# A change to a kernel

A Trainium2 kernel in raw Bass. Each change is traced through the code before it is run; then its result is given, and at the end why.

## The kernel

This version passes the check below. Parts that the changes do not touch are left out, as marked.

~~~python
import math
from contextlib import ExitStack
import concourse.bass as bass
from concourse import mybir
P = 128
F32 = mybir.dt.float32
F32R = mybir.dt.float32r
I32 = mybir.dt.int32
U32 = mybir.dt.uint32
ALU = mybir.AluOpType
ACT = mybir.ActivationFunctionType
AX = mybir.AxisListType
EPS = 1e-5
def flamingo_kernel(nc, x, ctxT, g_xattn, g_ffn, wqT, wkT, wvT, woT, w1_chunks, b1_cols, sW2, packs, sb2,
                    gW, gb, ident, masks, picks, consts, out):
    B, S, D = x.shape
    KP = ctxT.shape[1] // B
    KV = KP - 1
    H, DK = 16, 8
    HQ = 4
    HG = H // HQ
    GR = HQ * DK
    KS = 3 * GR
    KT = KS + HQ
    QIN, KIN = 4 * 16, 3 * 16
    GB = 4
    NG = B // GB
    GT = GB * S
    GK = GB * KP
    EP = gW.shape[1]
    E = EP - 1
    NCH = w1_chunks.shape[1]
    CR, CS = 2, 4
    K = 3
    SCALE = float(DK) ** -0.5
    HALF = NG // 2
    BT = HALF * GT
    BLK = 256
    BC = BLK // P
    NB = BT * K // BLK + E - 1
    NU = 2 * NB
    NW = -(-NB // 3)
    NX = NY = 4
    AREA = 4096
    SPARE = (E - 1) * AREA + BT + 2 * BLK
    HALF_ROWS = (E + 1) * AREA
    WPK = packs.shape[2]
    VP = 64
    ROUTE = 13
    PIECES = -(-NCH // 4)
    TABLE_AT = HALF * GB + 9
    xd = nc.dram_tensor("rows_by_expert", [2 * HALF_ROWS, D], F32)
    qd = nc.dram_tensor("q_split", [2, P, 2, GT], F32)
    kd = nc.dram_tensor("k_split", [2, P, 2, HQ * GK], F32)
    yd = [nc.dram_tensor(f"outs_by_block{h}", [NB * BLK, D], F32) for h in range(2)]
    with ExitStack() as ctx:
        def sb(name, shape, dt=F32):
            return ctx.enter_context(nc.sbuf_tensor(name, shape, dt))
        def sem(name):
            return ctx.enter_context(nc.semaphore(name))
# ... lines 61 to 72 left out
        after = con[:, 0:P]
# ... lines 74 to 77 left out
        before = con[:, at + 3 * E:at + 4 * E]
# ... lines 79 to 157 left out
        GBACK = GB * K * D
# ... lines 159 to 163 left out
        psum = ctx.enter_context(nc.psum_tensor("psum", [P, 8, 512], F32))
# ... lines 165 to 180 left out
        w_raw_next = [sem(f"w_raw{r}_next") for r in range(2)]
        rows_in = [sem(f"rows{r}_in") for r in range(NX)]
        pack_in = [sem(f"pack{r}_in") for r in range(NX)]
        rows_out = [sem(f"rows{r}_out") for r in range(NY)]
        back_in = [sem(f"back{j}_in") for j in range(NG - 1)]
        last_in = [sem(f"last{k}_in") for k in range(K)]
# ... lines 187 to 239 left out
        x2_hi_ready = sem("x2_hi_ready")
        x2_lo_ready = sem("x2_lo_ready")
        lg_done = sem("lg_done")
        soft_exp = sem("soft_exp")
        route_step = sem("route_step")
        rank_done = sem("rank_done")
# ... lines 246 to 280 left out
        MOE_IN = 6 * 16
        def front_bank(g, j):
            return psum[:, (5, 6, 7, 4)[j] if g == 0 else j if g == 1 else 5, :]
        def rank_ps(r):
            return psum[:, 6 if r < NG - 2 else 5, 256:256 + GB * EP]
        def logit_ps(r):
            return psum[:, 6 if r < NG - 2 else 5, 320:320 + GB * EP]
        table_ps = psum[:, 5, 384:512]
        def loads_of(g):
            return g // 2 + g % 2
        @block.sync
        def _(sp):
            def load_x(g):
                sp.dma_start(x_all[:, g * GB:(g + 1) * GB, :], x[g * GB:(g + 1) * GB, :, :].rearrange("b t d -> t b d")).then_inc(x_in[g], 16)
            def load_ctx(g):
                if g >= 2:
                    sp.wait_ge(v_done, g - 1)
                sp.dma_start(ctx_buf[:, g % 2, :], ctxT[:, g * GK:(g + 1) * GK]).then_inc(ctx_in[g % 2], 16)
# ... lines 299 to 306 left out
            def first_k(b):
                sp.wait_ge(k_sent, 16)
                for r, m in enumerate((0, 0, 1)):
                    sp.dma_start(k_heads[r * GR:(r + 1) * GR, 0, :, b].bitcast(F32).rearrange("p g h k -> p g (h k)"),
                                 kd[0].rearrange("(g p) m c -> m p g c", g=HG)[m, :, :, b * HQ * KP:(b + 1) * HQ * KP]).then_inc(k0_in[b], 16)
# ... lines 312 to 326 left out
            def zero_q(g, done):
                ends = P if g < 2 else KT
                sp.dma_start(q_stack[KS:ends, g % 2].bitcast(F32).rearrange("p g (b s) -> p (g b) s", b=GB), zero_rows[KS:ends, :].bitcast(F32).unsqueeze(1).broadcast_to([ends - KS, HG * GB, S])
                             ).then_inc(done, 16)
            def first_q(b):
                sp.wait_ge(q_sent, 16)
                for r, m in enumerate((0, 1, 0)):
                    sp.dma_start(q_stack[r * GR:(r + 1) * GR, 0, :, b * S:(b + 1) * S].bitcast(F32), qd[0].rearrange("(g p) m t -> m p g t", g=HG)[m, :, :, b * S:(b + 1) * S]
                                 ).then_inc(q0_in[b], 16)
# ... lines 336 to 343 left out
            def load_w1(p):
                ends = min(p * 4 + 4, NCH)
                sp.dma_start(w_raw[:, p % 2, 0:ends - p * 4, :], w1_chunks[:, p * 4:ends, :]).then_inc(w_raw_in[p % 2], 16)
            def pad_rows(h, e):
                row = sp.value_load(pad_row[0:1, h * E + e:h * E + e + 1], min_val=0, max_val=2 * HALF_ROWS - BLK)
                sp.dma_start(xd[bass.ds(row, BLK), :].rearrange("(p c) d -> p (c d)", c=BC), zeros[:, 0:BC * D]).then_inc(pads_in[h], 16)
# ... lines 350 to 412 left out
            for t in range(B):
# ... lines 414 to 427 left out
                if t == 27 or t == 29:
                    sp.wait_ge(pads_ready, 1)
                    for e in range(E // 2) if t == 27 else range(E // 2, E):
                        pad_rows(0, e)
            for u in range(NX):
                load_rows(u)
                load_pack(u)
            def store_rows(u):
                half, v = divmod(u, NB)
                sp.wait_ge(y_ready, u + 1)
                sp.dma_start(yd[half][v * BLK:(v + 1) * BLK, :].rearrange("(p c) d -> p c d", c=BC), y_rows[u % NY]).then_inc(rows_out[u % NY], 16)
# ... lines 439 to 453 left out
        def _(pool):
# ... lines 455 to 464 left out
            def pow1(g):
                pool.wait_ge(ln1_step, 3 * g + 3)
                if g >= 1:
                    pool.wait_ge(xn_ready, g * GB)
                nc.gpsimd.tensor_tensor(rstd1[:], var1[:], half_pow[:], ALU.pow).then_inc(ln1_rstd, 1)
            def pow2(r):
                pool.wait_ge(ln2_step, 2 * r + 2)
                if r >= 1:
                    pool.wait_ge(xn2_ready, r * GB)
                nc.gpsimd.tensor_tensor(rstd2[:], var2[:], half_pow[:], ALU.pow).then_inc(ln2_rstd, 1)
# ... lines 475 to 544 left out
            def pow_logits(r):
                pool.wait_ge(route_step, r * ROUTE + 4)
                nc.gpsimd.tensor_tensor(expd[:], euler[:].unsqueeze(2).broadcast_to([P, GB, E + K]), shifted[:], ALU.pow).then_inc(soft_exp, 1)
            later = [(NG - 3, m) for m in range(1, GB * K)] + [(r, m) for r in (NG - 2, NG - 1) for m in range(GB * K)]
# ... lines 549 to 567 left out
        def _(act):
            def lead_k(g):
                act.wait_ge(k_done, g + 1)
                if g >= 1:
                    act.wait_ge(k_masks_done, g)
                nc.scalar.activation(k_parts[:, 0, :], front_bank(g, 0)[:, 0:GK], ACT.Copy).then_inc(k_hi_ready, 1)
            def xT_leaves(g):
                act.wait_ge(xT_done, g + 1)
                nc.scalar.activation(xnT[:], front_bank(g, 1), ACT.Copy).then_inc(xT_out, 1)
            def lead_q(g):
                act.wait_ge(q_done, g + 1)
                if g >= 1:
                    act.wait_ge(q_sent, g * 16)
                nc.scalar.activation(q_parts[:, 0, :], front_bank(g, 2), ACT.Copy).then_inc(q_hi_ready, 1)
# ... lines 582 to 588 left out
            def apply2(r, first, end):
                act.wait_ge(shift2_ready, r + 1)
                for b in range(first, end):
                    ins = nc.scalar.activation(xn2_all[:, r * GB + b, :], x_all[:, r * GB + b, :], ACT.Identity, bias=shift2[:, b:b + 1], scale=rstd2[:, b:b + 1])
                ins.then_inc(xn2_ready, end - first)
            def lead_x2(r):
                act.wait_ge(x2T_done, r + 1)
                nc.scalar.activation(x2_hi[:], psum[:, 5, :], ACT.Copy).then_inc(x2_hi_ready, 1)
            def exp_logits(r):
                act.wait_ge(route_step, r * ROUTE + 4)
                nc.scalar.activation(expd[:], shifted[:], ACT.Exp).then_inc(soft_exp, 1)
            def max_rows(n):
                act.wait_ge(mT_done, n + 1)
                b, u = n % GB, n // GB % 2
                nc.scalar.activation(q_stack[KS:KT, u, :, b * S:(b + 1) * S], m_ps.rearrange("h (g s) -> h g s", g=HG), ACT.Copy).then_inc(m_ready, 1)
# ... lines 604 to 610 left out
            def oT_leaves(n):
                act.wait_ge(av_done, n + 1)
                if n >= 2:
                    act.wait_ge(t1_done, n - 1)
                nc.scalar.activation(oT[:, n % 2, :], a_ps[:, 0:2 * S], ACT.Copy).then_inc(oT_ready, 1)
            def onT_leaves(n):
                act.wait_ge(t2_done, n + 1)
                if n >= 2:
                    act.wait_ge(wo_done, n - 1)
                nc.scalar.activation(onT[:, n % 2, :], onT_ps, ACT.Copy).then_inc(onT_ready, 1)
            def lead_w1(p):
                chunks = slice(p * 4, min(p * 4 + 4, NCH))
                act.wait_ge(w_raw_in[p % 2] if p < 2 else w_raw_next[p % 2], max(p // 2, 1) * 16)
                nc.scalar.activation(w1[:, 0, chunks, :], w_raw[:, p % 2, 0:chunks.stop - p * 4, :], ACT.Copy).then_inc(w1_lead, 1)
            act.wait_ge(w_in, 6 * 16)
            nc.scalar.activation(ident_r[:], ident_sb[:], ACT.Copy).then_inc(id_ready, 1)
            lead_k(0)
            apply1(0, 0, GB)
            xT_leaves(0)
            lead_q(0)
            lead_k(1)
            act.wait_ge(picks_in, 16)
            nc.scalar.activation(k_heads[KS:P, 1].rearrange("p g b h k -> p g (b h k)"), picks_raw.unsqueeze(1).broadcast_to([P - KS, HG, HQ * GK]),
                                 ACT.Copy).then_inc(picks_ready[1], 1)
            apply1(1, 0, GB)
            xT_leaves(1)
            lead_q(1)
            act.wait_ge(gate_in, 32)
            nc.scalar.activation(tanh_g[:], gates[:], ACT.Tanh).then_inc(tanh_done, 1)
            for t in range(B):
                g, o = divmod(t, GB)
                ahead = g + 2 < NG
                max_rows(t)
                if t >= 2:
                    onT_leaves(t - 2)
                if o == 1 and ahead:
                    xT_leaves(g + 2)
                exps(t, 0)
                exps(t, 1)
                if t >= 1:
                    oT_leaves(t - 1)
                if o == 0 and ahead:
                    apply1(g + 2, 0, 2)
                if o == 3 and 1 <= g < NG:
                    apply2(g - 1, 2, GB)
                exps(t, 2)
                exps(t, 3)
                if o == 0 and ahead:
                    apply1(g + 2, 2, GB)
                if o == 1 and ahead:
                    lead_q(g + 2)
                if o == 1 and g >= 2:
                    exp_logits(g - 2)
                if o == 2 and ahead:
                    lead_k(g + 2)
                if o == 2 and 1 <= g < NG:
                    apply2(g - 1, 0, 2)
                if o == 3 and g >= 1:
                    lead_x2(g - 1)
                if t % 3 == 2 and t // 3 < PIECES:
                    lead_w1(t // 3)
            def lead_rows(u):
                act.wait_ge(turned, u + 1)
                if u >= 2:
                    act.wait_ge(l1_done, (u - 1) * CR)
                nc.scalar.activation(xs_hi[u % 2], psum[:, u % 2, 0:BLK], ACT.Copy).then_inc(xs_hi_ready, 1)
            def gelu(u):
                if u >= 2:
                    act.wait_ge(l2_done, u - 1)
                act.wait_ge(pack_in[u % NX], (u // NX + 1) * 16)
                for c in range(CR):
                    act.wait_ge(l1_done, u * CR + c + 1)
                    nc.scalar.activation(hid[u % 2][:, c, :], psum[:, 2 + c, 0:BLK], ACT.Gelu,
                                         bias=pack_now[u % NX][:, WPK - CR + c:WPK - CR + c + 1]).then_inc(gelu_done, 1)
            def pad_rows(h, e):
                row = act.value_load(pad_row[0:1, h * E + e:h * E + e + 1], min_val=0, max_val=2 * HALF_ROWS - BLK)
                act.dma_start(xd[bass.ds(row, BLK), :].rearrange("(p c) d -> p (c d)", c=BC), zeros[:, 0:BC * D]).then_inc(pads_in[h], 16)
            act.wait_ge(tanh_done, 1)
            nc.scalar.activation(gelu_probe[:], tanh_g[:], ACT.Gelu)
            lead_rows(0)
            lead_rows(1)
            onT_leaves(B - 2)
            oT_leaves(B - 1)
            for u in range(NU):
                gelu(u)
                if u == 0:
                    onT_leaves(B - 1)
                if 3 <= u < 5:
                    apply2(NG - 1, (u - 3) * 2, (u - 2) * 2)
                if u == 6:
                    lead_x2(NG - 1)
                if u == 19:
                    act.wait_ge(pads_ready, 2)
                if 19 <= u < 19 + E:
                    pad_rows(1, u - 19)
                if u + 2 < NU:
                    lead_rows(u + 2)
            def lead_shared(j):
                act.wait_ge(s_turned, j + 1)
                if j >= 2:
                    act.wait_ge(s_l1, (j - 1) * CS)
                nc.scalar.activation(s_hi[j % 2], psum[:, j % 2, :], ACT.Copy).then_inc(s_hi_ready, 1)
            def gelu_shared(j):
                if j >= 2:
                    act.wait_ge(s_l2, j - 1)
                elif j == 1:
                    act.wait_ge(l2_done, NU)
                    for r in range(NY):
                        act.wait_ge(rows_out[r], 16 * len(range(r, NU, NY)))
                for c in range(CS):
                    act.wait_ge(s_l1, j * CS + c + 1)
                    nc.scalar.activation(hid_s[j % 2][:, c, :], psum[:, (2, 3, 5, 7)[c], :], ACT.Gelu, bias=b1c[:, c:c + 1]).then_inc(s_gelu, 1)
            lead_shared(0)
            lead_shared(1)
            for j in range(NG):
                gelu_shared(j)
                if j + 2 < NG:
                    lead_shared(j + 2)
        @block.vector
        def _(dve):
            def tile(n):
                return x_all[:, n, :]
            def stats1_of(g):
                dve.wait_ge(x_in[g], 16)
                for b in range(GB):
                    ins = nc.vector.bn_stats(stats1[:, b, :], tile(g * GB + b))
                ins.then_inc(ln1_step, 1)
            def var1_of(g):
                dve.wait_ge(ln1_step, 3 * g + 1)
                for b in range(GB):
                    ins = nc.vector.bn_aggr(mv1[:, b, :], stats1[:, b, :])
                ins.then_inc(ln1_step, 1)
                dve.wait_ge(ln1_step, 3 * g + 2)
                nc.vector.tensor_scalar(var1[:], mv1[:, :, 1:2].rearrange("p b a -> p (b a)"), EPS, None, ALU.add).then_inc(ln1_step, 1)
            def shift1_of(g):
                dve.wait_ge(ln1_rstd, g + 1)
                if g >= 1:
                    dve.wait_ge(xn_ready, g * GB)
                nc.vector.scalar_tensor_tensor(shift1[:], mv1[:, :, 0:1].rearrange("p b a -> p (b a)"), -1.0, rstd1[:], ALU.mult, ALU.mult).then_inc(shift1_ready, 1)
            def trail_k(g):
                dve.wait_ge(k_hi_ready, g + 1)
                nc.vector.tensor_tensor(k_parts[:, 1, :], front_bank(g, 0)[:, 0:GK], k_parts[:, 0, :].bitcast(F32), ALU.subtract).then_inc(k_lo_ready, 1)
            def trail_q(g):
                dve.wait_ge(q_hi_ready, g + 1)
                nc.vector.tensor_tensor(q_parts[:, 1, :], front_bank(g, 2), q_parts[:, 0, :].bitcast(F32), ALU.subtract).then_inc(q_lo_ready, 1)
            def v_leaves(g):
                dve.wait_ge(v_done, g + 1)
                if g >= 2:
                    dve.wait_ge(av_done, (g - 1) * GB)
                nc.vector.tensor_copy(v_pad[0:KV, g % 2, :].rearrange("k (h c) -> k h c", c=VP // 2)[:, :, 0:DK],
                                      front_bank(g, 3)[0:KV, :].rearrange("k (h d) -> k h d", d=DK)).then_inc(v_out, 1)
            def maxima(n, hg):
                if hg == 0 and n >= 2:
                    dve.wait_ge(mT_done, n - 1)
                dve.wait_ge(s_done, n * HG + hg + 1)
                nc.vector.tensor_reduce(max_cols[:, n % 2, hg * HQ:(hg + 1) * HQ],
                                        s_ps[hg % 2][:, 0:HQ * KP].rearrange("q (h k) -> q h k", h=HQ), AX.X, ALU.max).then_inc(max_done, 1)
            def invert(n):
                dve.wait_ge(t1_done, n + 1)
                nc.vector.reciprocal(r_den[:], t_heads[:, :, 2 * DK:2 * DK + 2]).then_inc(r_ready, 1)
            def normalise(n):
                dve.wait_ge(r_ready, n + 1)
                if n >= 2:
                    dve.wait_ge(t2_done, n - 1)
                nc.vector.tensor_tensor(on[:, n % 2, :].rearrange("q (s h d) -> q s h d", h=2, d=DK),
                                        t_heads[:, :, 0:2 * DK].rearrange("q s (h d) -> q s h d", d=DK),
                                        r_den[:].unsqueeze(3).broadcast_to([P, H // 2, 2, DK]), ALU.mult).then_inc(on_ready, 1)
            def residual(n):
                dve.wait_ge(wo_done, n + 1)
                nc.vector.scalar_tensor_tensor(tile(n), y_ps, tanh_g[:, 0:1], tile(n), ALU.mult, ALU.add).then_inc(x1_done, 1)
            def stats2_of(n):
                dve.wait_ge(x1_done, n + 1)
                nc.vector.bn_stats(stats2[:, n % (2 * GB), :], tile(n)).then_inc(stats2_done, 1)
            def var2_of(r):
                dve.wait_ge(stats2_done, (r + 1) * GB)
                for b in range(GB):
                    ins = nc.vector.bn_aggr(mv2[:, b, :], stats2[:, r % 2 * GB + b, :])
                ins.then_inc(ln2_step, 1)
                dve.wait_ge(ln2_step, 2 * r + 1)
                nc.vector.tensor_scalar(var2[:], mv2[:, :, 1:2].rearrange("p b a -> p (b a)"), EPS, None, ALU.add).then_inc(ln2_step, 1)
            def shift2_of(r):
                dve.wait_ge(ln2_rstd, r + 1)
                if r >= 1:
                    dve.wait_ge(xn2_ready, r * GB)
                nc.vector.scalar_tensor_tensor(shift2[:], mv2[:, :, 0:1].rearrange("p b a -> p (b a)"), -1.0, rstd2[:], ALU.mult, ALU.mult).then_inc(shift2_ready, 1)
            def trail_x2(r):
                dve.wait_ge(x2_hi_ready, r + 1)
                nc.vector.tensor_tensor(x2_lo[:], psum[:, 5, :], x2_hi[:].bitcast(F32), ALU.subtract).then_inc(x2_lo_ready, 1)
            def add_bias(r):
                dve.wait_ge(lg_done, r + 1)
                nc.vector.tensor_tensor(logits[:], logit_ps(r).rearrange("p (b e) -> p b e", b=GB)[:, :, 0:E],
                                        gb_bc[:].unsqueeze(1).broadcast_to([P, GB, E]), ALU.add).then_inc(route_step, 1)
            def choose(r):
                largest(r)
                indices(r)
            def largest(r):
                dve.wait_ge(route_step, r * ROUTE + 1)
                for b in range(GB):
                    ins = nc.vector.max(top[:, b, :], logits[:, b, :])
                ins.then_inc(route_step, 1)
            def indices(r):
                done = r * ROUTE
                dve.wait_ge(route_step, done + 2)
                for b in range(GB):
                    ins = nc.vector.max_index(top_at[:, r, b, :], top[:, b, :], logits[:, b, :])
                ins.then_inc(route_step, 1)
                nc.vector.tensor_tensor(shifted[:, :, 0:E], logits[:], top[:, :, 0:1].broadcast_to([P, GB, E]), ALU.subtract)
                nc.vector.tensor_tensor(shifted[:, :, E:E + K], top[:, :, 0:K], top[:, :, 0:1].broadcast_to([P, GB, K]), ALU.subtract).then_inc(route_step, 1)
            def place(r):
                mark(r)
                weigh(r)
            def mark(r):
                done = r * ROUTE
                dve.wait_ge(route_step, done + 4)
                nc.vector.tensor_tensor(picked[:], expert_iota.unsqueeze(1).unsqueeze(1).broadcast_to([P, GB, K, E]),
                                        top_at[:, r, :, 0:K].unsqueeze(3).broadcast_to([P, GB, K, E]), ALU.is_equal).then_inc(route_step, 1)
                dve.wait_ge(route_step, done + 5)
                with nc.allow_low_precision(reason="zeros and ones"):
                    nc.vector.tensor_reduce(chosen[:, r % 2, :, 0:E], picked[:].rearrange("p b k e -> p b e k"), AX.X, ALU.add).then_inc(route_step, 1)
            def weigh(r):
                done = r * ROUTE
                dve.wait_ge(route_step, done + 6)
                dve.wait_ge(soft_exp, r + 1)
                nc.vector.tensor_reduce(total[:], expd[:, :, 0:E], AX.X, ALU.add).then_inc(route_step, 1)
                dve.wait_ge(route_step, done + 7)
                nc.vector.reciprocal(inverse[:], total[:]).then_inc(route_step, 1)
                nc.vector.tensor_reduce(chosen_sum[:], chosen[:, r % 2].bitcast(F32).rearrange("p b e -> p e b"), AX.X, ALU.add).then_inc(route_step, 1)
                dve.wait_ge(route_step, done + 9)
                nc.vector.scalar_tensor_tensor(gate_of[:, r * GB:(r + 1) * GB, :], expd[:, :, E:E + K], tanh_g[:, 1:2],
                                               inverse[:].unsqueeze(2).broadcast_to([P, GB, K]), ALU.mult, ALU.mult).then_inc(route_step, 1)
                if r % HALF == 0:
                    nc.vector.tensor_copy(seen[:, r + 1, :], chosen_sum[:]).then_inc(route_step, 1)
                else:
                    nc.vector.tensor_tensor(seen[:, r + 1, :], seen[:, r, :].bitcast(F32), chosen_sum[:], ALU.add).then_inc(route_step, 1)
            def add_base_row(r):
                dve.wait_ge(rank_done, r + 1)
                nc.vector.tensor_tensor(rank[:], rank_ps(r).rearrange("p (b e) -> p b e", b=GB)[:, :, 0:E],
                                        expert_base[r // HALF].unsqueeze(1).broadcast_to([P, GB, E]), ALU.add).then_inc(route_step, 1)
            def rows(r):
                done = r * ROUTE
                dve.wait_ge(route_step, done + 12)
                nc.vector.tensor_tensor(placed[:], picked[:], rank[:].unsqueeze(2).broadcast_to([P, GB, K, E]), ALU.mult).then_inc(route_step, 1)
                dve.wait_ge(route_step, done + 13)
                with nc.allow_low_precision(reason="whole numbers"):
                    nc.vector.tensor_reduce(row_of[:, r, :].rearrange("p (b k) -> p b k", b=GB), placed[:], AX.X, ALU.add).then_inc(rows_placed, 1)
            def table(h, step):
                ps = table_ps
                cols = slice(h * 3 * NW, (h + 1) * 3 * NW)
                if step == 0:
                    dve.wait_ge(counted, h + 1)
                    nc.vector.tensor_tensor(pad_row[:, h * E:(h + 1) * E], ps[0:1, 16:16 + E], expert_base[h][0:1, :], ALU.add).then_inc(pads_ready, 1)
                    nc.vector.tensor_copy(counts[:], ps[0:EP, 0:2]).then_inc(counts_out, 1)
                elif step == 1:
                    dve.wait_ge(expanded, h + 1)
                    nc.vector.tensor_scalar(filled[:], ps[:, 2:4], block_floor, None, ALU.is_gt).then_inc(filled_out, 1)
                elif step == 2:
                    dve.wait_ge(slotted, h + 1)
                    nc.vector.tensor_copy(slot_of[:], ps[:, 4:5]).then_inc(slot_out, 1)
                    dve.wait_ge(slot_out, h + 1)
                    nc.vector.tensor_scalar(block_at[:], slot_iota, slot_of[:, 0:1], filled[:, 0:1], ALU.is_equal, ALU.mult).then_inc(at_ready, 1)
                else:
                    dve.wait_ge(table_done, h + 1)
                    nc.vector.tensor_scalar(block_code[:], ps[0:1, 32:32 + 3 * NW], float(SPARE // BLK), None, ALU.add).then_inc(code_step, 1)
                    dve.wait_ge(code_step, 2 * h + 1)
                    by_word = block_code[:].rearrange("a (w k) -> a w k", k=3)
                    nc.vector.scalar_tensor_tensor(block_pair[:], by_word[:, :, 1], 256.0, by_word[:, :, 0], ALU.mult, ALU.add).then_inc(code_step, 1)
                    dve.wait_ge(code_step, 2 * h + 2)
                    nc.vector.scalar_tensor_tensor(block_words[:, h * NW:(h + 1) * NW], by_word[:, :, 2], 65536.0, block_pair[:], ALU.mult, ALU.add
                                                   ).then_inc(table_ready, 1)
                    nc.vector.tensor_scalar(block_expert[:, cols], ps[0:1, 72:72 + 3 * NW], float(E - 1), None, ALU.add).then_inc(table_ready, 1)
                    nc.vector.scalar_tensor_tensor(moved[:, h, :], ps[:, 112:112 + E], float(BLK), expert_base[h], ALU.mult, ALU.subtract).then_inc(table_ready, 1)
            def trail_rows(u):
                dve.wait_ge(xs_hi_ready, u + 1)
                nc.vector.tensor_tensor(xs_lo[u % 2], psum[:, u % 2, 0:BLK], xs_hi[u % 2].bitcast(F32), ALU.subtract).then_inc(xs_lo_ready, 1)
# ... lines 885 to 921 left out
            for t in range(B):
# ... lines 923 to 935 left out
                if o == 3 and g >= 2:
                    rows(g - 2)
                if t in (TABLE_AT, TABLE_AT + 1):
                    table(0, (t - TABLE_AT) * 2)
                if t >= 2:
                    residual(t - 2)
# ... lines 942 to 947 left out
                    invert(t - 1)
                    normalise(t - 1)
                if o == 0 and 1 <= g < NG - 1:
                    v_leaves(g + 1)
                if o == 1 and ahead:
                    trail_q(g + 2)
                if o == 2 and ahead:
                    trail_k(g + 2)
                if t >= 2:
                    stats2_of(t - 2)
                if o == 3 and g >= 1:
                    trail_x2(g - 1)
                if o == 3 and g + 3 < NG:
                    stats1_of(g + 3)
                    var1_of(g + 3)
                if t >= B - NX + 1:
                    stage(t - (B - NX + 1))
                if o == 0 and g >= 2:
                    add_bias(g - 2)
                if o == 2 and g >= 2:
                    add_base_row(g - 2)
                if t in (TABLE_AT, TABLE_AT + 1):
                    table(0, (t - TABLE_AT) * 2 + 1)
                if t == 3:
                    dve.wait_ge(moe_in, MOE_IN)
                    nc.vector.tensor_copy(after_r[:], after)
                    nc.vector.tensor_copy(gw_parts[:, 0, :], gw_sb[:]).then_inc(small_split, 1)
                    dve.wait_ge(small_split, 1)
                    nc.vector.tensor_tensor(gw_parts[:, 1, :], gw_sb[:], gw_parts[:, 0, :].bitcast(F32), ALU.subtract).then_inc(small_split, 1)
                    nc.vector.tensor_scalar(sb2_bc[:], sb2_bc[:], tanh_g[:, 1:2], None, ALU.mult).then_inc(sb2_scaled, 1)
            def back_rows(step):
                half, part = divmod(step, 8)
                quarter, part = divmod(part, 4)
                groups = slice(half * HALF + quarter * HALF // 2, half * HALF + (quarter + 1) * HALF // 2)
                shape = [P, GB * HALF // 2, K, E]
                dve.wait_ge(table_ready, half * 3 + 3)
                if step > 0:
                    dve.wait_ge(back_step, step)
                if part == 0:
                    ins = nc.vector.tensor_tensor(where[:], expert_iota.unsqueeze(1).unsqueeze(1).broadcast_to(shape),
                                                  top_at[:, groups, :, 0:K].rearrange("p j b k -> p (j b) k").unsqueeze(3).broadcast_to(shape), ALU.is_equal)
                elif part == 1:
                    ins = nc.vector.tensor_tensor(where[:], where[:], moved[:, half, :].unsqueeze(1).unsqueeze(1).broadcast_to(shape), ALU.mult)
                elif part == 2:
                    ins = nc.vector.tensor_reduce(move[:], where[:], AX.X, ALU.add)
                else:
                    ins = nc.vector.tensor_tensor(back_row[:, groups, :].rearrange("p j (b k) -> p (j b) k", b=GB),
                                                  row_of[:, groups, :].rearrange("p j (b k) -> p (j b) k", b=GB), move[:], ALU.add)
                ins.then_inc(back_step, 1)
            def add_base(j):
                dve.wait_ge(xn2_ready, (j + 1) * GB)
                dve.wait_ge(sb2_scaled, 1)
                group = x_all[:, j * GB:(j + 1) * GB, :]
                nc.vector.tensor_tensor(group, group, sb2_bc[:].unsqueeze(1).broadcast_to([P, GB, D]), ALU.add).then_inc(base_added, 1)
            def combine(j, k):
                if j < NG - 1:
                    dve.wait_ge(back_in[j], GB * K * 16)
                else:
                    dve.wait_ge(last_in[k], GB * 16)
                if k == 0:
                    dve.wait_ge(s_added, j + 1)
                else:
                    dve.wait_ge(combined, j * K + k)
                for b in range(GB):
                    t = j * GB + b
                    ins = nc.vector.scalar_tensor_tensor(x_all[:, t, :], back[j][:, k * GB + b, :], gate_of[:, t, k:k + 1], x_all[:, t, :],
                                                         ALU.mult, ALU.add)
                ins.then_inc(combined, 1)
            trail_rows(0)
            trail_rows(1)
            residual(B - 2)
            stats2_of(B - 2)
            add_bias(NG - 2)
            choose(NG - 2)
            invert(B - 1)
            normalise(B - 1)
            for u in range(NU):
                if u + 2 < NU:
                    trail_rows(u + 2)
                if u + NX - 1 < NU:
                    stage(u + NX - 1)
                rows_result(u)
                if u == 0:
                    residual(B - 1)
                    stats2_of(B - 1)
                if u == 1:
                    var2_of(NG - 1)
                if u == 2:
                    shift2_of(NG - 1)
                    mark(NG - 2)
                if u == 3:
                    weigh(NG - 2)
                if u == 4:
                    add_base_row(NG - 2)
                if u == 5:
                    rows(NG - 2)
                if u == 6:
                    trail_x2(NG - 1)
                if u == 9:
                    add_bias(NG - 1)
                    largest(NG - 1)
                if u == 10:
                    indices(NG - 1)
                if u == 12:
                    mark(NG - 1)
                if u == 13:
                    weigh(NG - 1)
                if u == 15:
                    add_base_row(NG - 1)
                    rows(NG - 1)
                if 17 <= u < 21:
                    table(1, u - 17)
                if 21 <= u < 21 + 8:
                    back_rows(u - 21)
                if 29 <= u < 29 + NG:
                    add_base(u - 29)
                if NB + 1 <= u < NB + 9:
                    back_rows(u - NB + 7)
            def trail_shared(j):
                dve.wait_ge(s_hi_ready, j + 1)
                nc.vector.tensor_tensor(s_lo[j % 2], psum[:, j % 2, :], s_hi[j % 2].bitcast(F32), ALU.subtract).then_inc(s_lo_ready, 1)
            def add_shared(j):
                dve.wait_ge(s_l2, j + 1)
                if j >= 1:
                    dve.wait_ge(s_added, j)
                group = slice(j * GB, (j + 1) * GB)
                nc.vector.tensor_tensor(mixed, psum[:, 4 + j % 2 * 2, :].rearrange("p (b d) -> p b d", b=GB), xn2_all[:, group, :], ALU.add).then_inc(s_mixed, 1)
                dve.wait_ge(s_mixed, j + 1)
                if j == 0:
                    dve.wait_ge(base_added, NG)
                nc.vector.scalar_tensor_tensor(x_all[:, group, :], mixed, tanh_g[:, 1:2], x_all[:, group, :], ALU.mult, ALU.add).then_inc(s_added, 1)
            trail_shared(0)
            trail_shared(1)
            for j in range(NG):
                if j + 2 < NG:
                    trail_shared(j + 2)
                add_shared(j)
                for i in ((0,), (1,), (), (2,), (3,), (), (), (4, 5, 6, 7))[j]:
                    for k in range(K):
                        combine(i, k)
        @block.tensor
        def _(pe):
            def front_k(g):
                pe.wait_ge(ctx_in[g % 2], (g // 2 + 1) * 16)
                if g >= 2:
                    pe.wait_ge(q_lo_ready, g + 1)
                nc.tensor.matmul(front_bank(g, 0)[:, 0:GK], w_kT[:], ctx_buf[:, g % 2, :], start=True, stop=True).then_inc(k_done, 1)
            def front_x(g):
                pe.wait_ge(xn_ready, (g + 1) * GB)
                if g == 2:
                    pe.wait_ge(k_lo_ready, 1)
                elif g >= 3:
                    pe.wait_ge(v_out, g)
                for b in range(GB):
                    ins = nc.tensor.transpose(front_bank(g, 1)[:, b * S:(b + 1) * S], xn[:, b, :], ident_sb[:])
                ins.then_inc(xT_done, 1)
            def front_q(g):
                pe.wait_ge(xT_out, g + 1)
                nc.tensor.matmul(front_bank(g, 2), w_qT[:], xnT[:], start=True, stop=True).then_inc(q_done, 1)
            def front_v(g):
                if g == 2:
                    pe.wait_ge(k_lo_ready, g + 1)
                elif g >= 3:
                    pe.wait_ge(x2_lo_ready, g - 2)
                for b in range(GB):
                    ins = nc.tensor.matmul(front_bank(g, 3)[0:KV, b * P:(b + 1) * P], ctx_buf[:, g % 2, b * KP:b * KP + KV], w_vT[:],
                                           start=True, stop=True)
                ins.then_inc(v_done, 1)
            def scores(n, hg):
                b, g = n % GB, n // GB
                if b == 0 and hg == 0:
                    if g < 2:
                        pe.wait_ge(picks_ready[g], 1)
                    if g == 0:
                        pe.wait_ge(q_zero_in, 16)
                        pe.wait_ge(k_lo_ready, 2)
                        pe.wait_ge(xT_out, 2)
                    else:
                        pe.wait_ge(k_in[g % 2], loads_of(g) * KIN)
                        pe.wait_ge(q_in[g % 2], loads_of(g) * QIN)
                if g == 0 and hg == 0:
                    pe.wait_ge(k0_in[b], KIN)
                    pe.wait_ge(q0_in[b], KIN)
                if n * HG + hg >= 2:
                    pe.wait_ge(max_done, n * HG + hg - 1)
                nc.tensor.matmul(s_ps[hg % 2][:, 0:HQ * KP].rearrange("q (h k) -> q h k", h=HQ), q_stack[:, g % 2, hg, b * S:(b + 1) * S],
                                 k_heads[:, g % 2, hg, b], start=True, stop=True).then_inc(s_done, 1)
            def turn_max(n):
                pe.wait_ge(max_done, n * HG + HG)
                if n == 0:
                    pe.wait_ge(v_out, 1)
                else:
                    pe.wait_ge(m_ready, n)
                for hg in range(HG):
                    ins = nc.tensor.matmul(m_ps[:, hg * S:(hg + 1) * S], max_cols[:, n % 2, hg * HQ:(hg + 1) * HQ], ident_r[:], start=True, stop=True)
                ins.then_inc(mT_done, 1)
            def scores_t(n, hg):
                b, g = n % GB, n // GB
                if n == 0 and hg == 0:
                    pe.wait_ge(q_lo_ready, 2)
                    pe.wait_ge(v_out, 2)
                if hg == 0:
                    pe.wait_ge(m_ready, n + 1)
                if n * HG + hg >= 2:
                    pe.wait_ge(exp_done, n * HG + hg - 1)
                for hh in range(HQ):
# ... lines 1154 to 1179 left out
            def turn_on(n):
                pe.wait_ge(on_ready, n + 1)
                nc.tensor.transpose(onT_ps, on[:, n % 2, :], ident_sb[:]).then_inc(t2_done, 1)
            def project(n):
                pe.wait_ge(onT_ready, n + 1)
                nc.tensor.matmul(y_ps, onT[:, n % 2, :], w_oT[:], start=True, stop=True).then_inc(wo_done, 1)
            def turn_x2(r):
                pe.wait_ge(xn2_ready, (r + 1) * GB)
                if r + 3 < NG:
                    pe.wait_ge(k_lo_ready, r + 4)
                elif r + 3 == NG:
                    pe.wait_ge(table_ready, 3)
                else:
                    pe.wait_ge(x2_lo_ready, r)
                for b in range(GB):
                    ins = nc.tensor.transpose(psum[:, 5, b * S:(b + 1) * S], xn2_all[:, r * GB + b, :], ident_sb[:])
                ins.then_inc(x2T_done, 1)
            def token_logits(r):
                pe.wait_ge(x2_lo_ready, r + 1)
                if r >= 1:
                    pe.wait_ge(route_step, (r - 1) * ROUTE + 1)
                for b in range(GB):
                    ps = logit_ps(r)[:, b * EP:(b + 1) * EP]
                    tokens = slice(b * S, (b + 1) * S)
                    nc.tensor.matmul(ps, x2_hi[:, tokens], gw_parts[:, 0, :], start=True, stop=False)
                    nc.tensor.matmul(ps, x2_hi[:, tokens], gw_parts[:, 1, :], start=False, stop=False)
                    ins = nc.tensor.matmul(ps, x2_lo[:, tokens], gw_parts[:, 0, :], start=False, stop=True)
                ins.then_inc(lg_done, 1)
            def ranks(r):
                if r >= 1:
                    pe.wait_ge(route_step, (r - 1) * ROUTE + 12)
                pe.wait_ge(route_step, r * ROUTE + 6)
                of = chosen[:, r % 2].rearrange("p b e -> p (b e)")
                ps = rank_ps(r)
                nc.tensor.matmul(ps, after_r[:], of, start=True, stop=False, skip_group_check=True)
                if r % HALF:
                    nc.tensor.matmul(ps.rearrange("p (b e) -> p b e", b=GB), ones_r[:],
                                     seen[:, r, :].unsqueeze(1).broadcast_to([P, GB, EP]), start=False, stop=False, skip_group_check=True)
                for b in range(1, GB):
                    ins = nc.tensor.matmul(ps[:, b * EP:GB * EP], ones_r[:], of[:, 0:(GB - b) * EP], start=False, stop=b == GB - 1, skip_group_check=True)
                ins.then_inc(rank_done, 1)
            def table(h, step):
                ps = table_ps
                if step == 0:
                    pe.wait_ge(route_step, (HALF * (h + 1) - 1) * ROUTE + 12)
                    nc.tensor.matmul(ps[0:2, 16:16 + EP], ones_r[:, 0:2], seen[:, (h + 1) * HALF, :], start=True, stop=True)
                    nc.tensor.matmul(ps[0:EP, 0:2], seen[:, (h + 1) * HALF, :], ones_r[:, 0:2], start=True, stop=True).then_inc(counted, 1)
                elif step == 1:
                    pe.wait_ge(counts_out, h + 1)
                    nc.tensor.matmul(ps[:, 2:4], expert_rows, counts[:], start=True, stop=True).then_inc(expanded, 1)
                elif step == 2:
                    pe.wait_ge(filled_out, h + 1)
                    nc.tensor.matmul(ps[:, 4:6], after, filled[:], start=True, stop=True).then_inc(slotted, 1)
                else:
                    pe.wait_ge(at_ready, h + 1)
                    nc.tensor.matmul(ps[0:1, 32:32 + 3 * NW], row_vals, block_at[:], start=True, stop=True)
                    nc.tensor.matmul(ps[0:1, 72:72 + 3 * NW], expert_vals, block_at[:], start=True, stop=True)
                    nc.tensor.matmul(ps[:, 112:112 + E], filled[:, 0:1].broadcast_to([P, P]), before, start=True, stop=True).then_inc(table_done, 1)
# ... lines 1238 to 1249 left out
            def turn_rows(u):
                pe.wait_ge(rows_in[u % NX], (u // NX + 1) * 16)
                if u >= 2:
                    pe.wait_ge(xs_lo_ready, u - 1)
                for c in range(BC):
                    ins = nc.tensor.transpose(psum[:, u % 2, c * P:(c + 1) * P], x_rows[u % NX][:, c, :], ident_sb[:])
                ins.then_inc(turned, 1)
            def layer1(u):
                pe.wait_ge(xs_lo_ready, u + 1)
                pe.wait_ge(staged, u + 1)
                for c in range(CR):
                    if u >= 1:
                        pe.wait_ge(gelu_done, (u - 1) * CR + c + 1)
                    ps = psum[:, 2 + c, 0:BLK]
                    nc.tensor.matmul(ps, w1_now[u % NX][:, 0, c, :], xs_hi[u % 2], start=True, stop=False)
                    nc.tensor.matmul(ps, w1_now[u % NX][:, 0, c, :], xs_lo[u % 2], start=False, stop=False)
                    nc.tensor.matmul(ps, w1_now[u % NX][:, 1, c, :], xs_hi[u % 2], start=False, stop=True).then_inc(l1_done, 1)
            def layer2(u):
                pe.wait_ge(gelu_done, (u + 1) * CR)
                if u >= 2:
                    pe.wait_ge(y_ready, u - 1)
                for b in range(BC):
                    for c in range(CR):
                        ins = nc.tensor.matmul(psum[:, 4 + u % 2 * 2, b * P:(b + 1) * P], hid[u % 2][:, c, b * P:(b + 1) * P],
                                               pack_now[u % NX][:, c * P:(c + 1) * P], start=c == 0, stop=c == CR - 1)
                ins.then_inc(l2_done, 1)
            for t in range(B):
                g, o = divmod(t, GB)
                ahead = g + 2 < NG
                turn_max(t)
                if t + 1 < B:
                    scores(t + 1, 0)
                    scores(t + 1, 1)
                if t >= 2:
                    turn_on(t - 2)
                if o == 1 and ahead:
                    front_x(g + 2)
                if t == TABLE_AT:
                    pe.wait_ge(v_out, NG)
                if t in (TABLE_AT, TABLE_AT + 1):
                    table(0, (t - TABLE_AT) * 2)
                scores_t(t, 0)
                scores_t(t, 1)
                if o == 1 and g >= 2:
                    pe.wait_ge(route_step, (g - 2) * ROUTE + 1)
                if o == 3 and g >= 2:
                    pe.wait_ge(route_step, (g - 2) * ROUTE + 12)
                if t >= 1:
                    values(t - 1)
                if t >= 2:
                    project(t - 2)
                if t + 1 < B:
                    scores(t + 1, 2)
                    scores(t + 1, 3)
                scores_t(t, 2)
                scores_t(t, 3)
                if t >= 1:
                    turn_o(t - 1)
                if o == 0 and 1 <= g < NG - 1:
                    front_v(g + 1)
                if o == 0 and g >= 2:
                    pe.wait_ge(small_split, 2)
                    token_logits(g - 2)
                if o == 1 and ahead:
                    front_q(g + 2)
                if o == 2 and ahead:
                    front_k(g + 2)
                if o == 2 and g >= 2:
                    if g == 2:
                        pe.wait_ge(zeroed, 2)
                    ranks(g - 2)
                if o == 3 and g >= 1:
                    turn_x2(g - 1)
                if t in (TABLE_AT, TABLE_AT + 1):
                    table(0, (t - TABLE_AT) * 2 + 1)
            turn_rows(0)
            turn_rows(1)
            turn_on(B - 2)
            values(B - 1)
            project(B - 2)
            token_logits(NG - 2)
            layer1(0)
            turn_o(B - 1)
            for u in range(NU):
                if u + 2 < NU:
                    turn_rows(u + 2)
                if u + 1 < NU:
                    layer1(u + 1)
                if u == 0:
                    turn_on(B - 1)
                layer2(u)
                if u == 0:
                    project(B - 1)
                if u == 4:
                    ranks(NG - 2)
                if u == 5:
                    pe.wait_ge(route_step, (NG - 2) * ROUTE + 12)
                    turn_x2(NG - 1)
                if u == 8:
                    token_logits(NG - 1)
                if u == 14:
                    ranks(NG - 1)
                if 16 <= u < 20:
                    table(1, u - 16)
            def turn_shared(j):
                if j >= 2:
                    pe.wait_ge(s_lo_ready, j - 1)
                for b in range(GB):
                    ins = nc.tensor.transpose(psum[:, j % 2, b * S:(b + 1) * S], xn2_all[:, j * GB + b, :], ident_sb[:])
                ins.then_inc(s_turned, 1)
            def layer1_shared(j):
                pe.wait_ge(s_lo_ready, j + 1)
                for c in range(CS):
                    if j >= 1:
                        pe.wait_ge(s_gelu, (j - 1) * CS + c + 1)
                    elif c < CR:
                        pe.wait_ge(gelu_done, NU * CR)
                    ps = psum[:, (2, 3, 5, 7)[c], :]
                    nc.tensor.matmul(ps, w1[:, 0, c, :], s_hi[j % 2], start=True, stop=False)
                    nc.tensor.matmul(ps, w1[:, 0, c, :], s_lo[j % 2], start=False, stop=False)
                    nc.tensor.matmul(ps, w1[:, 1, c, :], s_hi[j % 2], start=False, stop=True).then_inc(s_l1, 1)
            def layer2_shared(j):
                pe.wait_ge(s_gelu, (j + 1) * CS)
                if j >= 2:
                    pe.wait_ge(s_mixed, j - 1)
                else:
                    pe.wait_ge(y_ready, NU)
                for b in range(GB):
                    for c in range(CS):
                        ins = nc.tensor.matmul(psum[:, 4 + j % 2 * 2, b * P:(b + 1) * P], hid_s[j % 2][:, c, b * P:(b + 1) * P],
                                               w2_shared[:, c, :], start=c == 0, stop=c == CS - 1)
                ins.then_inc(s_l2, 1)
            turn_shared(0)
            turn_shared(1)
            layer1_shared(0)
            for j in range(NG):
                if j + 2 < NG:
                    turn_shared(j + 2)
                if j + 1 < NG:
                    layer1_shared(j + 1)
                layer2_shared(j)
_INS = ["x", "ctxT", "g_xattn", "g_ffn", "wqT", "wkT", "wvT", "woT", "w1_chunks", "b1_cols", "sW2", "packs", "sb2",
        "gW", "gb", "ident", "masks", "picks", "consts"]
def kernel(**inputs):
    import numpy as np
    import concourse.bacc as bacc
    from concourse.bass_utils import run_bass_kernel_spmd
    data = {k.replace("L0_xattn_", "").replace("L0_ffn_", ""): np.asarray(v) for k, v in inputs.items()}
    ctx = data.pop("ctx_1024")
    ctx = np.concatenate([ctx, ctx[:, -1:]], axis=1)
    data["ctxT"] = ctx.transpose(2, 0, 1).reshape(ctx.shape[2], -1)
    for n in "qkvo":
        data[f"w{n}T"] = data.pop(f"w_{n}").T
    d = data["sW1"].shape[1]
    experts = data["gW"].shape[1]
    data["w1_chunks"] = np.concatenate([w.reshape(len(w), d, -1, P).transpose(1, 0, 2, 3).reshape(d, -1, P) for w in (data["sW1"], data["rW1"])], axis=1)
    data["sW2"] = data["sW2"].reshape(-1, d)
    data["b1_cols"] = np.concatenate([b.reshape(-1, P) for b in (data["sb1"], data["rb1"])]).T
    w2 = data["rW2"].reshape(experts, 2, P, d).transpose(0, 2, 1, 3).reshape(experts, P, 2 * d)
    b2 = np.broadcast_to(data["rb2"][:, None, :], (experts, P, d))
    b1 = data["rb1"].reshape(experts, 2, P).transpose(0, 2, 1)
    data["packs"] = np.concatenate([w2, b2, b1], axis=2)
    data["packs"] = np.concatenate([data["packs"], np.zeros_like(data["packs"][:1])])
    data["ident"] = np.eye(P, dtype=np.float32)
    rows = np.arange(P)
    heads = np.arange(4)[None]
    data["masks"] = (rows[:, None] // 8 % 4 == heads).astype(np.float32)
    data["picks"] = np.tile(np.repeat(-1.0 * (rows[:32, None] == heads), ctx.shape[1], axis=1), 4).astype(np.float32)
    data["gW"] = np.concatenate([data["gW"], np.zeros((d, 1), np.float32)], axis=1)
    half = data["x"].shape[0] * data["x"].shape[1] // 2
    size = 256
    per = half // size
    blocks = -(-(half * 3 // size + experts - 1) // 3) * 3
    real = rows < experts * per
    after = rows[:, None] < rows[None]
    expert_rows = (rows[:, None] == rows[None] // per) & real[None] & (rows[:, None] < experts)
    iota = np.broadcast_to(np.arange(experts), (P, experts))
    before = rows[:, None] // per < np.arange(experts)[None]
    floor = np.where(real, rows % per * size, 1 << 24)
    area = 4096
    vals = (rows // per * area + rows % per * size - ((experts - 1) * area + half + 2 * size)) // size
    slots = np.broadcast_to(np.arange(blocks), (P, blocks))
    data["consts"] = np.concatenate([after, expert_rows, iota, iota * area, (iota + experts + 1) * area, before,
                                     np.stack([floor, vals, rows // per - (experts - 1)], axis=1), slots], axis=1).astype(np.float32)
    nc = bacc.Bacc("TRN2", target_bir_lowering=False, num_devices=1)
    arrays, args = {}, []
    for name in _INS:
        a = np.ascontiguousarray(data[name])
        arrays[f"in_{name}"] = a
        args.append(nc.dram_tensor(f"in_{name}", a.shape, mybir.dt.from_np(a.dtype), kind="ExternalInput").ap())
    shape = data["x"].shape
    args.append(nc.dram_tensor("out_0", shape, F32, kind="ExternalOutput").ap())
    flamingo_kernel(nc, *args)
    r = run_bass_kernel_spmd(nc, [arrays], core_ids=[0])
    return r.results[0]["out_0"]
~~~

## The check

Each version is built for the chip and then run in the instruction-level simulator with its race detector on. The run must end, and the outputs must be finite and agree with the reference within bounds. A version can fail by a data race, a semaphore race, a deadlock, NaN or inf, wrong values, a read of memory that it has not written, or a refusal by the build. The simulator fills memory that was never written with NaN and refuses most reads of bytes that still belong to an earlier tile.

## Change 1, to the kernel above

~~~diff
--- before.py
+++ after.py
@@ -699,10 +699,10 @@
                     apply2(NG - 1, (u - 3) * 2, (u - 2) * 2)
                 if u == 6:
                     lead_x2(NG - 1)
-                if u == 19:
+                if u == 20:
                     act.wait_ge(pads_ready, 2)
-                if 19 <= u < 19 + E:
-                    pad_rows(1, u - 19)
+                if 20 <= u < 20 + E:
+                    pad_rows(1, u - 20)
                 if u + 2 < NU:
                     lead_rows(u + 2)
             def lead_shared(j):
@@ -1035,14 +1035,14 @@
                 if u == 2:
                     shift2_of(NG - 1)
                     mark(NG - 2)
-                if u == 3:
+                if u == 5:
                     weigh(NG - 2)
-                if u == 4:
-                    add_base_row(NG - 2)
-                if u == 5:
-                    rows(NG - 2)
                 if u == 6:
                     trail_x2(NG - 1)
+                if u == 7:
+                    add_base_row(NG - 2)
+                if u == 8:
+                    rows(NG - 2)
                 if u == 9:
                     add_bias(NG - 1)
                     largest(NG - 1)
@@ -1050,17 +1050,18 @@
                     indices(NG - 1)
                 if u == 12:
                     mark(NG - 1)
-                if u == 13:
+                if u == 15:
                     weigh(NG - 1)
-                if u == 15:
+                if u == 17:
                     add_base_row(NG - 1)
                     rows(NG - 1)
-                if 17 <= u < 21:
-                    table(1, u - 17)
-                if 21 <= u < 21 + 8:
-                    back_rows(u - 21)
-                if 29 <= u < 29 + NG:
-                    add_base(u - 29)
+                if 19 <= u < 23:
+                    table(1, u - 19)
+                if 23 <= u < 23 + 8:
+                    back_rows(u - 23)
+                if 31 <= u < 33:
+                    for j in range((u - 31) * 4, (u - 30) * 4):
+                        add_base(j)
                 if NB + 1 <= u < NB + 9:
                     back_rows(u - NB + 7)
             def trail_shared(j):
@@ -1340,17 +1341,19 @@
                 layer2(u)
                 if u == 0:
                     project(B - 1)
-                if u == 4:
+                if u == 5:
+                    pe.wait_ge(route_step, (NG - 2) * ROUTE + 1)
+                    turn_x2(NG - 1)
+                if u == 7:
+                    pe.wait_ge(x2_lo_ready, NG)
                     ranks(NG - 2)
-                if u == 5:
+                if u == 8:
                     pe.wait_ge(route_step, (NG - 2) * ROUTE + 12)
-                    turn_x2(NG - 1)
-                if u == 8:
                     token_logits(NG - 1)
-                if u == 14:
+                if u == 16:
                     ranks(NG - 1)
-                if 16 <= u < 20:
-                    table(1, u - 16)
+                if 18 <= u < 22:
+                    table(1, u - 18)
             def turn_shared(j):
                 if j >= 2:
                     pe.wait_ge(s_lo_ready, j - 1)
~~~

### Trace

1. Hunks in order.
 - ACT: the `pads_ready` wait and `pad_rows(1, ...)` move from u = 19 to u = 20 (`pad_row`, `xd`, `pads_in[1]`).
 - DVE, group NG-2: `weigh` moves from u = 3 to 5, `add_base_row` from 4 to 7, `rows` from 5 to 8. `trail_x2(NG-1)` stays at 6 and now precedes the last two (bank 5, `route_step`, `rows_placed`).
 - DVE, group NG-1: `weigh` moves from 13 to 15; `add_base_row` and `rows` from 15 to 17.
 - DVE: `table(1)` moves to u = 19..22, `back_rows(0..7)` to 23..30, and `add_base` runs four per trip at 31 and 32.
 - PE: `turn_x2(NG-1)` at u = 5 waits only for `(NG-2)*ROUTE+1`. `ranks(NG-2)` moves from 4 to 7 behind `x2_lo_ready >= NG`. The `+12` wait moves to u = 8. `ranks(NG-1)` moves to 16 and `table(1)` to 18..21.

2. Sizes. The tuple indexed by j in the last DVE loop has eight entries, so NG = 8, B = 32, HALF = 4. A whole-bank group gives S = 128, BT = 2048, and NB = 24 + E - 1. E is not printed. The table columns 32, 72, 112 bound 3*NW to 40 and E to 16. With E near 8, NB = 31 and NU = 62; in general NB = 23 + E.

3. Bank 5 at PE u = 5. `logit_ps(6)` and `rank_ps(6)` are both in bank 5, and `turn_x2(7)` writes all 512 columns of it. Can it overwrite logits that are still to be read? `token_logits(6)` is issued before the loop, and `add_bias(6)` is the only reader of its PSUM; `largest` and `indices` read `logits` in SBUF. The new wait is for 6*13+1 = 79, which is `add_bias(6)`'s increment at completion. `turn_x2(7)` also waits `xn2_ready >= 32` and, in its else branch, `x2_lo_ready >= 7`. The old ranks are no longer in the bank at this time, since `ranks(6)` now comes later. The write is ordered.

4. Bank 5 at PE u = 7. Can `ranks(6)`, whose first matmul has `start=True`, destroy or collide with the transposed x2? Readers are `lead_x2(7)` on ACT and `trail_x2(7)` on DVE. The latter begins with `dve.wait_ge(x2_hi_ready, r + 1)` = 8, which ACT's copy raises. PE waits `x2_lo_ready, NG` = 8, raised by `trail_x2(7)`. Both reads have completed before the first ranks matmul. The Trainium skill says two engines on one bank and quadrant collide whatever the columns; here the semaphores keep them apart.

5. Bank 5 at PE u = 8. `token_logits(7)` writes columns 320 upward while `add_base_row(6)` reads columns 256 upward. The wait is 6*13+12 = 90. Counting DVE increments for r = 6: add_bias 79, largest 80, indices 81 and 82, mark 83 and 84, weigh 85 to 89 (total, inverse, chosen_sum, gate, seen), add_base_row 90, rows 91. So 90 means the read is finished. The moved wait stands before the matmuls. The accumulation flags are also safe: the ranks group is closed and read before the next `start` clears bits.

6. Is `route_step` still raised in group order? DVE order is weigh(6) at 5, add_base_row(6) at 7, rows(6) at 8, add_bias(7) at 9, indices(7) at 10, mark(7) at 12, weigh(7) at 15, add_base_row(7) and rows(7) at 17. Group 6 ends at 91 before group 7 starts with 92. All these increments come from DVE in queue order, so no count can be met by another group's increment.

7. Single buffers. `picked` is rewritten by mark(7) at 12 after rows(6) at 8. `rank` is read by rows(6) behind the wait for 90 and rewritten at 17. `expd` is rewritten by `pow_logits(7)`, which waits 7*13+4 = 95; weigh(6) ended at 89. `seen[:, 6]` for ranks(6) is written by weigh(5); the ranks wait for 5*13+12 = 77 covers it. `seen[:, 7]` for ranks(7) is covered by 90, and `chosen[:, 1]` by 97. x2_hi is rewritten by ACT only after `x2T_done` = 8, which PE raises after the group 6 logits completed through 79.

8. Deadlock around u = 5..8.
 - PE u = 5 needs apply2(7) from ACT u = 3 and 4, which need `shift2_of(7)` at DVE u = 2 and l1 results up to layer1(4), issued at PE u = 3.
 - ACT u = 6 runs gelu(6), whose layer1(6) was issued at PE u = 5 before the extra block, then lead_x2.
 - DVE u = 6 needs lead_rows(8), at the end of ACT u = 6, which needs turned 9 from the start of PE u = 6.
 - PE u = 7 waits for `trail_x2(7)` after layer2(7), so no DVE u = 6 dependency is behind it.
 - DVE u = 7 waits `rank_done >= 7`, from PE u = 7.
 - PE u = 8 waits 90 from DVE u = 7, which needs layer2(7) at most.
 Every arrow goes backward in issue order. `rows_result`, `stage` are left out; the step assumes no unseen wait beyond their block index.

9. Pool. weigh(6) waits `soft_exp >= 7`; `pow_logits(6)` needs 82, given before the DVE loop. Part of Pool's program is left out, `scatter` and `gather` among it. The DVE events Pool is seen to wait on keep their relative order: 82, then rows(6), then 95, then rows(7). A Pool queue that served the old order likely does not turn cyclic from this delay, unless DVE now waits, ahead of a delayed event, for Pool work queued behind Pool's wait for it.

10. PE u = 16 to 21. ranks(7) waits 97, from mark(7) at DVE 12; its logits were read at 92. add_base_row(7) at DVE 17 gets rank_done 8 from PE 16. `table(1, 0)` at PE 18 waits (8-1)*13+12 = 103, raised at DVE 17. Step 1 at PE 19 waits `counts_out >= 2` from DVE 19, where rows_result(19) needs layer2(19), issued before that wait. Steps 2 and 3 repeat the one-trip lag. `seen[:, 8]` was written by weigh(7) before 103. No cycle.

11. Pads. ACT u = 20 waits `pads_ready >= 2`, raised in DVE u = 19 after PE 18's counts. DVE u = 19 needs lead_rows(21), at the end of ACT u = 19, and gelu(19), both earlier. The last pad is issued at u = 19 + E = NB - 4. PE first needs half 1 rows in turn_rows(NB) at u = NB - 2, and ACT's lead_rows(NB) is at the same u. `load_rows` is left out, so its wait on `pads_in[1]` is not visible, but the pads depend on no half 1 block.

12. Table use. `table(1, 3)` ends at DVE 22; `stage(NB)` is issued at u = NB - 3, at least 28 with E = 8. `back_rows(0..7)` ends at 30 and the next eight start at NB + 1 = 32 or more, so `back_step` stays sequential. Half 0 uses `table_ready >= 3`, met long before.

13. `add_base`: u = 31 gives j = 0..3, u = 32 gives j = 4..7, all below NU. That is eight increments, so `base_added >= NG` in add_shared(0) is met. Each waits `xn2_ready >= (j+1)*4`, at most 32, reached at ACT u = 4, so ACT's reads of x_all are done. Combines start after `s_added`. No two calls overlap in rows.

14. No operand shape, engine or memory changes, so the build has nothing new to refuse. The riskiest new access is `ranks(NG-2)` on bank 5 after the transposed x2; it is closed by `pe.wait_ge(x2_lo_ready, NG)`, with the `+12` wait protecting the reverse direction before `token_logits(NG-1)`. The remaining doubt is in the left-out Pool and sync lines. The forecast is a pass.

Verdict before the run: it passes the check (chance of passing: 90 in 100).

### Result

The version passed the check. It also gave the right result on a Trainium2 chip.

## Why change 1 passed

A near version failed with a data race:

~~~text
PsumBankConflict: PSUM bank conflict (core 0): DVE READ(psum) and the earlier PE WRITE(psum) both use PSUM bank 5, partitions 0-31, and nothing orders them: the earlier instruction is PE instruction #1750 and engine DVE is only synchronized with PE instructions through #1733.
Prior Instruction I-11005 :  PE Matmult out=[dt.float32@psum_set+2864:[[4096, 128], [1, 16]]] in=[dt.float32r@chosen_set:[[128, 128], [1, 16]], dt.float32r@ones_r_set:[[128, 128], [1, 128]]] start_tensor_calc=False stop_tensor_calc=True tile_size=(128, 128) tile_position=(0, 0)  update:S[rank_done]++1
[cut]
~~~

From that version to this one:

~~~diff
--- before.py
+++ after.py
@@ -1346,4 +1346,5 @@
                     turn_x2(NG - 1)
                 if u == 7:
+                    pe.wait_ge(x2_lo_ready, NG)
                     ranks(NG - 2)
                 if u == 8:
~~~

The change turns bank 5's order round. Before it, `ranks(NG - 2)` at u = 4 preceded `turn_x2(NG - 1)`, and `pe.wait_ge(route_step, (NG - 2) * ROUTE + 12)` kept the transposes off the unread ranks. Now the transposes come first, and `ranks(NG - 2)` at u = 7 writes a bank that `trail_x2(NG - 1)` may still be reading. `pe.wait_ge(x2_lo_ready, NG)` closes this: `trail_x2` raises the semaphore to 8 when it finishes, and it had itself waited for ACT's copy through `x2_hi_ready`.

The near version lacks only that line. Its message names a `ranks` matmul, since it updates `rank_done`. Output offset 2864 less 5*512 is 304, or 256 + 48, inside `rank_ps`. The unordered DVE read is not named, but the code leaves `trail_x2(NG - 1)`: `add_base_row` waits for `rank_done`, and the one added line, which waits for the semaphore that `trail_x2` raises, removes the fault.

The reverse direction is held by `(NG - 2) * ROUTE + 12` = 90 before `token_logits(NG - 1)`. The deciding rule, which the message applies and the Trainium skill states, is that two engines on one PSUM bank and quadrant need an order, whatever the columns. Here the columns overlap as well: `trail_x2` reads all 512 of bank 5, so without the wait `ranks(NG - 2)` could also overwrite transposed values in columns 256 to 319 before they are read. Within this kernel the wait supplies the order. The near version was not run on a chip here.

The trace in hindsight. The forecast was right. Step 4 decided it, with step 5 for the opposite direction.

Two wordings are false. Step 8 says 90 "needs layer2(7) at most"; `add_base_row(6)` also waits for `rank_done` = 7 from `ranks(6)`, issued after `layer2(7)`. The order still goes backward. Step 1 says `turn_x2(NG-1)` "waits only for" 79; it also waits `xn2_ready` at 32 and `x2_lo_ready` at 7, as step 3 states. Step 9 also claims more than the page shows: of the four DVE events that Pool "is seen to wait on", the printed Pool lines show only 82 and 95, in `pow_logits`; no printed line waits on `rows(6)` or `rows(7)`, and `scatter` and `gather` are not printed.

The example E = 8 was conditional. The message's 16 columns at 256 + 48 give EP = 16, E = 15, NB = 38, NU = 76, and the formulas of steps 11 and 12 still hold.

Steps 8 to 12 rested partly on left-out `rows_result`, `stage`, `load_rows` and Pool lines; the pass settles those doubts for this run.

To carry over. When two writers of one PSUM bank swap their issue order, check that the writer now second waits for every engine still reading the first one's result, even at other columns, and recheck the wait for the opposite direction.
